# A change to a kernel

A Trainium2 kernel in raw Bass. Each change is traced through the code before it is run; then its result is given, and at the end why.

## The inputs

The reference program's inputs, by name, type and shape:

~~~text
x: float32 [6250, 128]
src: int32 [106250]
dst: int32 [106250]
edge_type_4: int32 [106250]
edge_weight: float32 [106250]
L0_gnn_W: float32 [128, 128]
L0_gnn_b: float32 [128]
L1_gnn_W1: float32 [4, 256, 128]
L1_gnn_b1: float32 [4, 128]
L1_gnn_W2: float32 [4, 128, 128]
L1_gnn_b2: float32 [4, 128]
L1_gnn_W_ih: float32 [384, 128]
L1_gnn_W_hh: float32 [384, 128]
L1_gnn_b_ih: float32 [384]
L1_gnn_b_hh: float32 [384]
~~~

## The kernel

This version passes the check below. Parts that the changes do not touch are left out, as marked.

~~~python
from contextlib import ExitStack
import numpy as np
import concourse.bass as bass
from concourse import mybir
from concourse.alu_op_type import AluOpType as ALU
F32 = mybir.dt.float32
BF16 = mybir.dt.bfloat16
I32 = mybir.dt.int32
ACT = mybir.ActivationFunctionType
AX = mybir.AxisListType.X
P = 128
WIN = 32
GT = 4
PR = 2
GP = GT // PR
NG = 4
UT = GT * NG
CW = 125
# ... lines 19 to 22 left out
def gnn_program(nc, x, src, dst, etype, eweight, W0, b0, W1, b1, W2, b2, Wih, Whh, bih, bhh, out):
    N, D = x.shape
    E = src.shape[0]
    T = W1.shape[0]
    KEYS = WIN * T
    NCH = N // CW
    NTILE = -(-E // P)
    NB = -(-NTILE // UT)
    NT = NB * UT
    NBLK = 4
    PB = NT // PR // NBLK
    NCOL = NT + UT
    NW = -(-N // WIN)
    NPAD = NW * WIN
    LASTB = NPAD - WIN
    PIECES = ((0, 16), (16, 32), (32, NCH))
    NPC = len(PIECES)
    assert NBLK * PB * PR == NT and PB <= P
    assert D == P and KEYS == P and NCH * CW == N and CW <= P
    h0_tab = nc.dram_tensor("h0_tab", [N, D], F32).ap()
    p_tab = nc.dram_tensor("p_tab", [N, T * D], F32).ap()
# ... lines 44 to 49 stand in the diff
    with ExitStack() as ctx:
        def sb(name, shape, dt=F32):
            return ctx.enter_context(nc.sbuf_tensor(name, shape, dt))
        def sem(name):
            return ctx.enter_context(nc.semaphore(name))
        xs = sb("xs", [P, NCH + 1, D + T])
        accs = sb("accs", [P, NPAD * T])
        acc0 = accs[:, 0:NPAD]
        cnt = accs[0:T + 1, NPAD:2 * NPAD]
        A0 = 2 * NPAD
        def tmp(n, dt=F32):
            t = accs[0:PB, A0 + n * ECOL:A0 + (n + 1) * ECOL]
            return (t if dt == F32 else t.bitcast(dt)).rearrange("p (g e) -> p g e", g=NBLK)
        ECOL = NBLK * PR * P
# ... lines 64 to 69 stand in the diff
        src_t = sb("src_t", [P, NCOL], I32)
        src4_t = sb("src4_t", [P, NCOL], I32)
        base_row = sb("base_row", [1, PB * (NBLK + 1)], I32)
        base_f = sb("base_f", [PB, NBLK])
        base_i = sb("base_i", [PB, NBLK + 1], I32)
        oct_f = sb("oct_f", [PB, 4])
        tile_no = sb("tile_no", [PB, NBLK])
        late = sb("late", [PB, NBLK])
        top = sb("top", [PB, NBLK])
        low = sb("low", [PB, NBLK])
        bad = sb("bad", [PB, 5, NBLK])
        badp = sb("badp", [P, 2])
        tiny = sb("tiny", [P, 2])
        part = sb("part", [P, 1])
# ... lines 84 to 86 left out
        ident = sb("ident", [P, P])
        ones = sb("ones", [P, P])
        iota = sb("iota", [P, KEYS])
# ... lines 90 to 95 left out
        whh = sb("whh", [P, 3, D])
        b1r = sb("b1r", [P, T * D])
        bg = sb("bg", [P, 6])
        brz = sb("brz", [P, 2])
# ... lines 100 to 106 stand in the diff
        qwin = sb("qwin", [P, NG, GP, D])
        nodehot = sb("nodehot", [P, NG, GT, WIN])
        nodew = sb("nodew", [P, NG, GT, WIN])
        typew = sb("typew", [P, NG, GT, T + 1])
        stats = sb("stats", [P, 1, 6])
        mv = sb("mv", [P, 2])
        mv2 = sb("mv2", [P, 2, 2])
        sd2 = sb("sd2", [P, 2])
        sd = sb("sd", [P, 1])
        rs = sb("rs", [P, 1])
        st = sb("st", [P, 3, T * D])
        h1b = sb("h1b", [P, 2, CW])
        h1s = h1b[:, 0, :]
        g_more = sb("g_more", [P, 2, GT, D])
        x1s = st[0:CW, 0, 2 * P:3 * P]
        w_raw = qwin[:, :, :, :].rearrange("p a b d -> p (a b) d")[:, 0:7, :]
        zrows = rows[:, 0, :, :].rearrange("p t d -> p (t d)")
        xstats = rows[0:CW, 1, :, :].rearrange("p t d -> p (t d)")[:, 0:NCH * 6].rearrange("p (c k) -> p c k", k=6)
# ... lines 125 to 127 left out
        x_rows = accs[0:CW, 0:LIN].rearrange("p (c d) -> p c d", d=D)
        TG = [(c, min(4, NCH - c)) for c in range(0, NCH, 4)]
        hot_rows = hot[:, :, :, :].rearrange("p a b k -> p a (b k)")
        def table_rows(k):
            m = accs[0:CW, LIN + k * 4 * D:LIN + (k + 1) * 4 * D] if k < len(TG) - 1 else G[0:CW, 0, :, :].rearrange("p t d -> p (t d)")
            return m[:, 0:TG[k][1] * D].rearrange("p (c d) -> p c d", d=D)
        x_lin = x.rearrange("(p c) d -> p c d", p=CW)
        h0_lin = h0_tab.rearrange("(p c) d -> p c d", p=CW)
        x_mod = x.rearrange("(c p) d -> p c d", p=CW)
        HALVES = (slice(0, 112), slice(112, CW))
# ... lines 138 to 144 stand in the diff
        NPAIR = NCH // 2
        NOCT = NT // (NBLK * PR)
        F0 = LIN
        Z0 = F0 + R0 * TO * FW
        assert NOCT == PB and Z0 <= NPAD * T and TO == 2 * GT and NCH == 2 * NPAIR and F0 + (len(TG) - 1) * 4 * D <= A0 and HR * TO * CW <= LIN
        from_t = nodehot[0:CW, :, :, :].rearrange("p a b n -> p (a b n)")[:, 0:NOCT]
        next_t = nodehot[0:CW, :, :, :].rearrange("p a b n -> p (a b n)")[:, NOCT:2 * NOCT]
        def slot0(k):
# ... lines 153 to 158 stand in the diff
        cnt_pair = cntb[0:T, :, :].rearrange("p a n -> p (a n)")
        hot_st = hot[0:CW, :, :, :].rearrange("p a b k -> p a (b k)")
        def p_st(k):
            return (st[0:CW, 1, :], hot_st[:, 0, :])[k]
        def q_st(k):
            return (st[0:CW, 2, :], hot_st[:, 1, :])[k]
        def slot1(k):
            if k < NG:
# ... lines 167 to 176 stand in the diff
        pb = [ctx.enter_context(nc.psum_tensor(f"bank{i}", [P, 512], F32)) for i in range(8)]
# ... lines 178 to 184 stand in the diff
            "swept0 swept1 shift "
            "mid_d mid_a mid_p st_c st_h st_p st_q upd_d upd_a upd_p upd_ld upd_st "
            "iota_set c_var c_sqrt c_nrm c_hT c_h1 c_p c_pe c_q c_qe "
            "u_agg u_aggc u_gate u_rz u_pre u_tanh u_new u_out u_add").split()}
# ... lines 189 to 194 stand in the diff
            def __init__(self, key, names, ahead=1):
                self.sem, self.names, self.m, self.ahead = s[key], names.split(), len(names.split()), ahead
            def start(self, eng):
                eng.sem_inc(self.sem, self.ahead * self.m)
            def at(self, name, c, back=0):
                return c * self.m + ((self.ahead - back) * self.m + self.names.index(name) + 1)
            def wait(self, eng, name, c, back=0):
                eng.wait_ge(self.sem, self.at(name, c, back))
            def done(self, ins):
                ins.then_inc(self.sem, 1)
        MD = Steps("mid_d", "x1 stats mean eps inv twice half rstd h q")
# ... lines 206 to 218 left out
        def bcast(ap, n):
            return ap.unsqueeze(2).to_broadcast([ap.shape[0], ap.shape[1], n])
        def mid(ap, n):
            return ap.unsqueeze(1).to_broadcast([ap.shape[0], n, ap.shape[1]])
        def load_edges(eng, ap, to, pads, ev):
# ... lines 224 to 227 left out
            eng.dma_start(flat[n_full:PB, 0:n_tail], ap[E - n_tail:E].rearrange("(a e) -> a e", a=1)).then_inc(s[ev], 16)
        EDGES_IN = 3 * 16
        EDGE_BANK = (4, 6, 4, 6, 4, 6)
        iota_p = pb[1][:, 0:P]
# ... lines 232 to 235 left out
        def sp_prologue(eng):
# ... lines 237 to 244 left out
            for a, b in PIECES:
                for h in HALVES:
                    eng.dma_start(xs[h, a:b, 0:D], x_mod[h, a:b, :]).then_inc(s["x_again"], 16)
# ... lines 248 to 252 left out
            with nc.allow_non_contiguous_dma(reason="one column of 104 numbers"):
                eng.dma_start(base_tab[0:NT // PR].rearrange("(p g) -> p g", p=PB), base_i[:, 0:NBLK]).then_inc(s["baseout"], 16)
                eng.dma_start(base_tab[NT // PR:].rearrange("(p a) -> p a", a=1), base_i[:, NBLK:]).then_inc(s["baseout"], 16)
# ... lines 256 to 261 left out
        def act_prologue(eng):
            eng.dma_start(w_raw[:, 0, :], W0).then_inc(s["w0_in"], 16)
            eng.dma_start(b0bc[:, :], b0.rearrange("(a d) -> a d", a=1).to_broadcast([P, D])).then_inc(s["bias_in"], 16)
            eng.dma_start(b1r[:, :], b1.rearrange("(a t) d -> a (t d)", a=1).to_broadcast([P, T * D])).then_inc(s["bias_in"], 16)
# ... lines 266 to 273 left out
        def act_w0(eng):
            eng.wait_ge(s["w0_in"], 17)
            eng.activation(w0t[:, :], pb[2][:, 0:D], ACT.Copy).then_inc(s["w0_set"], 1)
        def act_weights(eng):
# ... lines 278 to 280 left out
            eng.activation(bg[:, :], pb[3][:, 384:390], ACT.Copy).then_inc(s["sets"], 1)
# ... lines 282 to 288 left out
        def act_float(eng, k, a, a_i):
            eng.wait_ge(s[k], EDGES_IN)
            eng.activation(a, a_i, ACT.Copy).then_inc(s["floats"], 1)
# ... lines 292 to 295 left out
        def act_edges(eng, arrays):
            for n in arrays:
                to = (src_t, typ_t, rel_t, w_t, src4_t, key_t)[n]
                eng.wait_ge(s["preT"], n + 1)
                b = EDGE_BANK[n]
                half = NT // 2
# ... lines 302 to 306 left out
                ins.then_inc(s["preC"], 1)
        def act_wrap(eng, to, copied):
            eng.wait_ge(s["preC"], copied)
            eng.activation(to[:, NT:], to[:, 0:UT], ACT.Copy).then_inc(s["wrap"], 1)
        def pe_prologue(eng):
            eng.wait_ge(s["const"], 3)
            eng.wait_ge(s["scan"], 1)
            eng.matmul(pb[4][:, 0:1], ones[0:PB, :], badp[0:PB, 0:1], start=True, stop=True).then_inc(s["flagsum"], 1)
            eng.wait_ge(s["oct"], 1)
            eng.matmul(pb[5][:, 0:PB], ones[0:PB, :], oct_d[:, :], start=True, stop=True).then_inc(s["rows_out"], 1)
            eng.wait_ge(s["w0_in"], 16)
            eng.transpose(pb[2][:, 0:D], w_raw[:, 0, :], ident[:, :]).then_inc(s["w0_in"], 1)
        def pe_table(eng):
            def turn(k):
                c, n = TG[k]
                i = next(i for i, (a, b) in enumerate(PIECES) if a <= c < b)
                for q in ("norm0_a", "norm0_d", "norm0_p"):
                    eng.wait_ge(s[q], i + 1)
                if k >= 2:
                    eng.wait_ge(s["tab_c"], k - 1)
                for j in range(n):
                    ins = eng.transpose(pb[k % 2][:, j * CW:(j + 1) * CW], x_rows[:, c + j, :], ident[0:CW, 0:CW])
                ins.then_inc(s["tab_t"], 1)
# ... lines 330 to 343 left out
        def pe_weights(eng):
# ... lines 345 to 351 left out
            eng.transpose(pb[3][:, 384:390], bg_raw, ident[0:6, 0:6]).then_inc(s["wT"], 1)
        def pe_edges(eng, arrays):
            eng.wait_ge(s["prep"], 1)
            for n, (a, k, v) in list(enumerate(((src_a, "floats", 1), (typ_a, "floats", 2), (rel_a, "rel_in", 1),
# ... lines 356 to 359 left out
                if n >= 2:
                    eng.wait_ge(s["preC"], n - 1)
# ... lines 362 to 366 left out
                ins.then_inc(s["preT"], 1)
# ... lines 368 to 380 left out
        def pool_edges(eng):
            eng.memset(xs[:, :, D:D + T], 0.0)
            eng.memset(xs[:, NCH, 0:D], 0.0).then_inc(s["xs_pad"], 1)
        in_order = [0]
        def seq(eng, ins):
            in_order[0] += 1
            ins.then_inc(s["step"], 1)
            eng.wait_ge(s["step"], in_order[0])
        def dve_pads(eng):
            eng.memset(dst_i[LR:PB, :, :], int(FAR)).then_inc(s["pads"], 1)
            eng.memset(src_i[LR:PB, :, :], 0).then_inc(s["pads"], 1)
            eng.memset(typ_i[LR:PB, :, :], 0).then_inc(s["pads"], 1)
            eng.memset(w_a[LR:PB, :, :], 0.0).then_inc(s["pads"], 1)
        def dve_scan(eng):
# ... lines 395 to 412 left out
            eng.tensor_reduce(badp[0:PB, 0:1], bad[:, :, :], mybir.AxisListType.XY, ALU.max).then_inc(s["scan"], 1)
        def dve_octets(eng):
            seq(eng, eng.tensor_scalar(oct_f[:, 2:3], oct_f[:, 1:2], float(CW), None, ALU.mult))
            seq(eng, eng.tensor_tensor(oct_f[:, 3:4], oct_f[:, 0:1], oct_f[:, 2:3], ALU.subtract))
            eng.tensor_scalar(oct_d[:, :], ident[0:PB, 0:PB], oct_f[:, 3:4], None, ALU.mult).then_inc(s["oct"], 1)
        def dve_flag(eng):
# ... lines 419 to 421 left out
            eng.tensor_scalar(badp[:, 1:2], badp[:, 0:1], -1.0, 1.0, ALU.mult, ALU.add).then_inc(s["prep"], 1)
            eng.wait_ge(s["prep"], 2)
            eng.tensor_scalar(base_f[:, :], base_f[:, :], badp[0:PB, 1:2], None, ALU.mult).then_inc(s["prep"], 1)
            seq(eng, eng.tensor_scalar(oct_f[:, 1:3], oct_f[:, 1:3], badp[0:PB, 1:2], None, ALU.mult))
            eng.tensor_copy(base_i[:, NBLK:NBLK + 1], oct_f[:, 1:2]).then_inc(s["prep"], 1)
            eng.wait_ge(s["prep"], 3)
            eng.tensor_copy(base_i[:, 0:NBLK], base_f[:, :]).then_inc(s["prep"], 1)
            eng.tensor_scalar(oct_f[:, 3:4], badp[0:PB, 1:2], float(CW), None, ALU.mult).then_inc(s["rel_go"], 1)
        def dve_masks(eng):
            eng.wait_ge(s["rows_out"], 1)
            eng.tensor_scalar(from_t, pb[5][0:CW, 0:PB], part[0:CW, :], None, ALU.is_le)
            eng.tensor_scalar(next_t, pb[5][0:CW, 0:PB], part[0:CW, :], None, ALU.is_gt).then_inc(s["masks"], 1)
        pool_order = [0]
        def pool_seq(eng, ins):
            pool_order[0] += 1
            ins.then_inc(s["pstep"], 1)
            eng.wait_ge(s["pstep"], pool_order[0])
        def pool_rel(eng):
            eng.wait_ge(s["rel_go"], 1)
            dst_o, rel_o, key_o = (a.rearrange("p g e -> p (g e)") for a in (dst_i, rel_a, key_a))
            pool_seq(eng, eng.tensor_scalar(rel_o, dst_o, oct_f[:, 2:3], None, ALU.subtract))
            pool_seq(eng, eng.tensor_scalar(key_o, rel_o, float(CW) - 0.5, oct_f[:, 3:4], ALU.is_gt, ALU.mult))
            eng.tensor_tensor(rel_o, rel_o, key_o, ALU.subtract).then_inc(s["rel_in"], 1)
        def dve_keys(eng):
            eng.wait_ge(s["rel_in"], 1)
            eng.wait_ge(s["floats"], 2)
# ... lines 448 to 453 stand in the diff
        def ln_dve(eng, S, A, c, src_rows, to):
            var, sq, r = mv[0:CW, 1:2], sd[0:CW, :], rs[0:CW, :]
            apart(eng)
# ... lines 457 to 461 left out
            S.done(eng.tensor_scalar(var, var, EPS, None, ALU.add))
# ... lines 463 to 468 left out
            S.wait(eng, "half", c)
# ... lines 470 to 484 left out
        def dve_variance(eng, b):
# ... lines 486 to 493 left out
            eng.tensor_scalar(va, va, EPS, None, ALU.add).then_inc(s["stats0"], 1)
        def dve_scales(eng, b):
# ... lines 496 to 502 left out
            eng.scalar_tensor_tensor(sh, sh, -1.0, r, ALU.mult, ALU.mult).then_inc(s["stats0"], 1)
            eng.tensor_scalar(q, r, 2.0, None, ALU.mult).then_inc(s["stats0"], 1)
# ... lines 505 to 519 left out
        def dve_table(eng, ks):
            eng.wait_ge(s["bias_in"], 32)
            for k in ks:
                n = TG[k][1]
                eng.wait_ge(s["tab_m"], k + 1)
                eng.tensor_tensor(table_rows(k), pb[2 + k % 2][0:CW, 0:n * D].rearrange("p (c d) -> p c d", d=D),
                                  mid(b0bc[0:CW, :], n), ALU.add).then_inc(s["tab_e"], 1)
# ... lines 527 to 534 left out
        def layer(eng, step, chunk, sweep_start=None, sweep_end=None):
# ... lines 536 to 549 left out
        class Group:
            def __init__(self, j, n, q, ahead=0):
# ... lines 552 to 556 left out
                turn = 1 if q + ahead < NG else 2
# ... lines 558 to 561 left out
        def pairs_in(eng, key, g, back=0, p=0):
            eng.wait_ge(s[key], g.pair + (RING * GP - back * GP + p))
        def bases(eng, pair, many, top=LASTB):
            _, v = nc.values_load_multi_w_load_instructions(
                base_row[0:1, pair:pair + many], engines=[eng.engine], min_val=0, max_val=top,
                skip_runtime_bounds_check_because="they were clamped to this range")
            return v
        def first_rownos(eng, layer_no, table, ev):
            eng.tensor_copy(rowno[:, layer_no, :], table[:, 0:UT]).then_inc(s[ev], NG)
        def next_rownos(eng, layer_no, table, ev, g):
            eng.tensor_copy(rowno[:, layer_no, g.slot * GT:(g.slot + 1) * GT],
                            table[:, bass.ds(g.col + UT, GT)]).then_inc(s[ev], 1)
        def sums_in(eng, key, pairs):
            eng.wait_ge(s[key], pairs + RING * GP)
        def l0_pool(eng):
# ... lines 577 to 584 left out
            eng.memset(accs[:, 0:A0], 0.0).then_inc(s["zero"], 1)
            def step(j, n, q, w, left):
# ... lines 587 to 589 left out
                for t in range(GT):
                    k = g.slot * GT + t
                    eng.indirect_dma_start(G[:, g.slot, t, :], None, h0_tab,
                                           bass.IndirectOffsetOnAxis(rowno[:, 0, k:k + 1], 0)).then_inc(s_g0[g.slot], 16)
            layer(eng, step, lambda c, pairs, k: None, sweep_end=sweep_end)
        def l0_dve(eng):
            eng.sem_inc(s["hot0"], RING)
            eng.sem_inc(s["acc0"], RING * GP)
            MD.start(eng)
            eng.wait_ge(s["x_again"], X_AGAIN)
            eng.wait_ge(s["wrap"], 1)
            first_rownos(eng, 0, src_t, "idx0")
            eng.wait_ge(s["zero"], 1)
            def hots(g):
# ... lines 604 to 607 left out
                eng.tensor_tensor(nodehot[:, g.slot], mid(iota[:, 0:WIN], GT), bcast(rel_t[:, cols], WIN),
                                  ALU.is_equal).then_inc(s["dv0"], 1)
                eng.wait_ge(s["dv0"], g.gi + 1)
                eng.tensor_tensor(nodew[:, g.slot], nodehot[:, g.slot], bcast(w_t[:, cols], WIN),
                                  ALU.mult).then_inc(s["hot0"], 1)
            AHEAD = 2
            def step(j, n, q, w, left):
# ... lines 615 to 620 left out
                for p in range(GP):
# ... lines 622 to 626 left out
                    eng.tensor_tensor(a, o[0:T + 1, 256 + p * WIN:256 + (p + 1) * WIN], a, ALU.add).then_inc(s["acc0"], 1)
# ... lines 628 to 630 left out
            def sweep_end(w):
                eng.wait_ge(s["hot0"], (w + 1) * (NB * NG) + RING)
                eng.tensor_scalar(rel_t[:, :], rel_t[:, :], float(-WIN), None, ALU.add).then_inc(s["shift"], 1)
# ... lines 634 to 758 left out
        def l1_sp(eng):
# ... lines 760 to 770 left out
            def windows(g, w):
                eng.wait_ge(*grp("exp1", g, NG))
                for p in range(GP):
                    b = w * WIN
                    eng.dma_start(qwin[:, g.slot, p, :], q_rows[bass.ds(b * T, KEYS), :]).then_inc(s_q[g.slot], 16)
# ... lines 776 to 783 left out
        def l1_dve(eng):
            eng.sem_inc(s["hot1"], RING)
            eng.sem_inc(s["sum1"], RING)
            eng.sem_inc(s["acc1"], RING * GP)
# ... lines 788 to 791 left out
            eng.wait_ge(s["zeroed"], 1)
            MA.wait(eng, "zero", NCH - 1)
            def hots(g):
                eng.wait_ge(*grp("out1", g, NG))
                eng.tensor_tensor(hot[:, g.slot], mid(iota[:, :], GT), bcast(key_t[:, bass.ds(g.col, GT)], KEYS),
                                  ALU.is_equal).then_inc(s["hot1"], 1)
            def total(g):
                eng.wait_ge(*grp("exp1", g))
                eng.wait_ge(s_g1[g.slot], g.gathered)
                eng.wait_ge(*grp("out1", g, 2))
                eng.tensor_tensor(rows[:, g.two], pb[2 + g.two][:, :].rearrange("p (t d) -> p t d", d=D), G[:, g.slot],
                                  ALU.add).then_inc(s["sum1"], 1)
                next_rownos(eng, 1, src4_t, "idx1", g)
            def step(j, n, q, w, left):
# ... lines 806 to 810 left out
                eng.wait_ge(*grp("out1", g))
                for p in range(GP):
                    pairs_in(eng, "acc1", g, p=p)
                    a = accs[:, bass.ds(w * WIN * T, KEYS)]
                    eng.tensor_tensor(a, pb[4 + g.two][:, p * KEYS:(p + 1) * KEYS], a, ALU.add).then_inc(s["acc1"], 1)
# ... lines 816 to 819 left out
            def sweep_end(w):
                eng.wait_ge(s["hot1"], (w + 1) * (NB * NG) + RING)
                eng.tensor_scalar(key_t[:, :], key_t[:, :], float(-KEYS), None, ALU.add).then_inc(s["shift"], 1)
                eng.wait_ge(s["shift"], w + (1 + NW))
                eng.wait_ge(s["swept1"], w + 1)
            def chunk(c, pairs, k):
                d, n_, z, r, h = gru[:, 4, :], gru[:, 3, :], gru[:, 2, :], gru[:, 1, :], h1s[:, :]
# ... lines 827 to 843 left out
        def l1_act(eng):
            eng.sem_inc(s["tc1"], RING)
# ... lines 846 to 848 left out
            def hot_copy(g):
                eng.wait_ge(*grp("tr1", g))
                eng.wait_ge(*grp("exp1", g, 2))
                eng.activation(hotT[:, g.two, :], pb[g.two][:, :], ACT.Copy).then_inc(s["tc1"], 1)
            def relu(g):
                eng.wait_ge(*grp("sum1", g))
                eng.activation(rows[:, g.two], rows[:, g.two], ACT.Relu).then_inc(s["relu1"], 1)
# ... lines 856 to 880 left out
        def l1_pe(eng):
# ... lines 882 to 888 left out
            def turn(g):
                eng.wait_ge(*grp("hot1", g))
                eng.wait_ge(*grp("tc1", g, 2))
                for t in range(GT):
                    ins = eng.transpose(pb[g.two][:, t * P:(t + 1) * P], hot[:, g.slot, t, :], ident[:, :])
                ins.then_inc(s["tr1"], 1)
            def expand(g):
                eng.wait_ge(*grp("tc1", g))
                eng.wait_ge(s_q[g.slot], g.loaded)
                eng.wait_ge(*grp("sum1", g, 2))
                for t in range(GT):
                    ins = eng.matmul(pb[2 + g.two][:, t * D:(t + 1) * D], hotT[:, g.two, t * P:(t + 1) * P],
                                     qwin[:, g.slot, t // PR, :], start=True, stop=True)
                ins.then_inc(s["exp1"], 1)
            def sums(g):
# ... lines 904 to 909 left out
                ins.then_inc(s["out1"], 1)
# ... lines 911 to 921 left out
            def chunk(c, pairs, k):
# ... lines 923 to 941 left out
                if k == 2:
                    UD.wait(eng, "new", c)
                    UD.wait(eng, "out", c, 1)
                    UP.done(eng.transpose(pb[7][0:CW, 256:256 + D], gru[:, 4, :], ident[:, :]))
            layer(eng, step, chunk, sweep_start)
        def ready(c):
            return NG * (c + LAG)
        def chunk_at(g, after):
            c, r = divmod(g - after, NG)
# ... lines 951 to 957 stand in the diff
            c, r = divmod(o - after - 2 * (LAG + 1), 4)
            return c if r == 0 and 0 <= c < NPAIR else None
        def f0_pool(eng):
            h0_stored(eng)
            eng.wait_ge(s["preT"], 6)
            eng.wait_ge(s["preC"], 1)
            for o in range(NOCT):
                if o >= R0:
                    eng.wait_ge(s["out0"], o - R0 + 1)
                for t in range(TO):
                    k = o * TO + t
                    eng.indirect_dma_start(slot0(o % R0)[:, t, 0:D], None, h0_tab,
                                           bass.IndirectOffsetOnAxis(src_t[:, k:k + 1], 0)).then_inc(s_g0[o % R0], 16)
        def f0_dve(eng):
            eng.wait_ge(s["preC"], 4)
            eng.wait_ge(s["tab_c"], len(TG))
            eng.wait_ge(s["xs_pad"], 1)
            eng.tensor_copy(iota_p, iota[:, :]).then_inc(s["iota_set"], 1)
# ... lines 976 to 978 left out
            def hots(o):
# ... lines 980 to 983 left out
                eng.tensor_tensor(ones_of(o % HR), mid(iota_p[:, 0:CW], TO), bcast(rel_t[:, cols], CW),
                                  ALU.is_equal).then_inc(s["hot0"], 1)
            def variance(p):
                eng.wait_ge(s["acc0"], 4 * p + 2 * (LAG + 1))
# ... lines 988 to 995 left out
                eng.tensor_scalar(var2, var2, EPS, None, ALU.add).then_inc(s["c_var"], 1)
# ... lines 997 to 1009 left out
            def q_out(p):
                eng.wait_ge(s["c_q"], p + 1)
                eng.wait_ge(s["st_q"], p * 32 + 16)
                for k in range(2):
                    ins = eng.tensor_tensor(q_st(k), pb[PQ_BANK[k]][0:CW, :], b1r[0:CW, :], ALU.add)
                ins.then_inc(s["c_qe"], 1)
            def gather_sums(o, b):
                eng.wait_ge(s["out0"], o + 1)
                if o:
                    eng.wait_ge(s["acc0"], o)
                else:
                    eng.wait_ge(s["x_again"], X_AGAIN)
                got = pb[SUM_BANK[o % 4]][0:CW, 0:FW]
                for n, m in ((0, from_t), (1, next_t)):
                    a = xs[0:CW, bass.ds(b + n, 1), :].rearrange("p a f -> p (a f)")
                    ins = eng.scalar_tensor_tensor(a, got, m[:, o:o + 1], a, ALU.mult, ALU.add)
                ins.then_inc(s["acc0"], 1)
# ... lines 1027 to 1039 left out
        def f0_act(eng):
            h0_stored(eng)
            eng.wait_ge(s["preT"], 6)
            ZW = -(-(NPAD * T - Z0) // NPAIR)
            def zero(ap):
                eng.activation(ap, nought[0:ap.shape[0], :].to_broadcast([ap.shape[0], ap.shape[1]]), ACT.Copy).then_inc(s["zeroed"], 1)
            def weigh(o):
                G0 = slot0(o % R0)
                eng.wait_ge(s_g0[o % R0], 16 * TO * (o // R0 + 1))
# ... lines 1049 to 1054 left out
            def hidden(p):
# ... lines 1056 to 1058 left out
                eng.wait_ge(s["st_h"], p * 16 + 16)
                eng.wait_ge(s["st_c"], p * 16 + 16)
                eng.activation(h1_pair, pb[4][:, 0:2 * CW], ACT.Relu, scale=2.0)
                eng.activation(cnt_pair, pb[4][0:T, 256:256 + 2 * CW], ACT.Copy).then_inc(s["c_h1"], 1)
# ... lines 1063 to 1068 stand in the diff
                    ins = eng.activation(p_st(k), pb[PQ_BANK[k]][0:CW, :], ACT.Copy)
                ins.then_inc(s["c_pe"], 1)
            for o in range(-WEIGHED0, STEPS0):
                if o + WEIGHED0 < NOCT:
                    weigh(o + WEIGHED0)
                if (p := pair_at(o, A_HID)) is not None:
                    hidden(p)
                if (p := pair_at(o, D_ROOT)) is not None:
                    root(p)
                if (p := pair_at(o, A_P)) is not None:
# ... lines 1079 to 1081 left out
            eng.wait_ge(s["out0"], NOCT)
            zero(accs[:, 0:HR * TO * CW])
            zero(accs[:, F0:Z0])
        def f0_pe(eng):
            eng.wait_ge(s["preC"], 6)
            eng.wait_ge(s["sets"], 1)
            eng.wait_ge(s["w12_in"], W12_IN)
            def octet(o):
                eng.wait_ge(s["hot0"], o + 1)
                eng.wait_ge(s["dv0"], o + 1)
                if o >= 4:
                    eng.wait_ge(s["acc0"], o - 3)
# ... lines 1094 to 1097 left out
            def turned(p):
                eng.wait_ge(s["c_nrm"], p + 1)
                if p:
                    eng.wait_ge(s["c_h1"], p)
                for k in range(2):
                    eng.transpose(pb[4][:, k * CW:(k + 1) * CW], st[0:CW, 0, k * D:(k + 1) * D], ident[0:CW, 0:CW])
                for k in range(2):
                    ins = eng.transpose(pb[4][0:T, 256 + k * CW:256 + (k + 1) * CW], xs[0:CW, 2 * p + k, D:FW], ident[0:CW, 0:CW])
                ins.then_inc(s["c_hT"], 1)
# ... lines 1107 to 1114 left out
            for o in range(STEPS0):
                if o < NOCT:
                    octet(o)
                if (p := pair_at(o, P_TURN)) is not None:
                    turned(p)
                if (p := pair_at(o, P_Q)) is not None:
                    rows_of(p, w1b, ("c_pe", p + 1), "c_q")
                if (p := pair_at(o, P_P)) is not None:
                    rows_of(p, w1a, ("c_qe", p) if p else None, "c_p")
        def f0_sp(eng):
            c_rows = c_tab.rearrange("(c t) n -> t c n", t=T)
            h_rows = h_tab.rearrange("(c f) n -> f c n", f=P)
            for p in range(NPAIR):
                eng.wait_ge(s["c_h1"], p + 1)
                eng.dma_start(c_rows[:, 2 * p:2 * p + 2, :], cntb[0:T, :, :]).then_inc(s["st_c"], 16)
                eng.dma_start(h_rows[:, 2 * p:2 * p + 2, :], h1b[:, :, :]).then_inc(s["st_h"], 16)
                eng.wait_ge(s["c_pe"], p + 1)
                for k in range(2):
                    c = 2 * p + k
                    eng.dma_start(p_tab[c * CW:(c + 1) * CW, :], p_st(k)).then_inc(s["st_p"], 16)
                eng.wait_ge(s["c_qe"], p + 1)
                for k in range(2):
                    c = 2 * p + k
                    eng.dma_start(q_tab[c * CW:(c + 1) * CW, :], q_st(k)).then_inc(s["st_q"], 16)
        def f1_pool(eng):
            eng.wait_ge(s["out0"], NOCT)
            eng.wait_ge(s["preC"], 5)
            eng.wait_ge(s["st_p"], ALL_STORED)
            for g in range(NGRP):
                if g >= R1:
                    eng.wait_ge(s["sum1"], g - R1 + 1)
                for t in range(GT):
                    k = g * GT + t
                    eng.indirect_dma_start(slot1(g % R1)[:, t, :], None, p_rows,
                                           bass.IndirectOffsetOnAxis(src4_t[:, k:k + 1], 0)).then_inc(s_g1[g % R1], 16)
        def f1_sp(eng):
            for k in ("st_p", "st_q"):
                eng.wait_ge(s[k], ALL_STORED)
            for k in ("st_h", "st_c"):
                eng.wait_ge(s[k], 16 + 16 * NPAIR)
            def windows(g, base):
                if g >= NG:
                    eng.wait_ge(s["exp1"], g - NG + 1)
# ... lines 1158 to 1163 stand in the diff
                eng.dma_start(h1b[:, c % 2, :], h_tab[c * P:(c + 1) * P, :]).then_inc(s_ld[c % 2], 16)
                eng.dma_start(cntb[0:T, c % 2, :], c_tab[c * T:(c + 1) * T, :]).then_inc(s_ld[c % 2], 16)
            def finished(c):
                eng.wait_ge(s["u_add"], c + 1)
                eng.dma_start(out[c * CW:(c + 1) * CW, :], o_st[0:CW, :]).then_inc(s["upd_st"], 16)
            for g in range(-2, STEPS1):
                if g + 2 < NGRP:
# ... lines 1171 to 1179 stand in the diff
            h0_stored(eng)
            dve_gate_bias(eng)
            for k in ("st_p", "st_q"):
                eng.wait_ge(s[k], ALL_STORED)
# ... lines 1184 to 1190 stand in the diff
                eng.wait_ge(s_g1[g % R1], 16 * GT * (g // R1 + 1))
                if g >= 2:
                    eng.wait_ge(s["out1"], g - 1)
                eng.tensor_tensor(rows[:, g % 2], pb[2 + g % 2][:, :].rearrange("p (t d) -> p t d", d=D), slot1(g % R1),
                                  ALU.add).then_inc(s["sum1"], 1)
            d, n_, z, r = gru[:, 4, :], gru[:, 3, :], gru[:, 2, :], gru[:, 1, :]
            def candidate(c):
                eng.wait_ge(s["u_rz"], c + 1)
                if c:
                    eng.wait_ge(s["u_out"], c)
                seq(eng, eng.scalar_tensor_tensor(d, pb[7][:, 128:128 + CW], bg[:, 5:6], r, ALU.add, ALU.mult))
                eng.tensor_tensor(d, pb[7][:, 0:CW], d, ALU.add).then_inc(s["u_pre"], 1)
            def blend(c):
                eng.wait_ge(s["u_tanh"], c + 1)
                seq(eng, eng.tensor_tensor(d, h1b[:, c % 2, :], n_, ALU.subtract))
                seq(eng, eng.tensor_tensor(d, d, z, ALU.mult))
                eng.tensor_tensor(d, d, n_, ALU.add).then_inc(s["u_new"], 1)
# ... lines 1208 to 1244 stand in the diff
            def agg_copy(c):
                eng.wait_ge(s["u_agg"], c + 1)
                if c:
                    eng.wait_ge(s["u_gate"], c)
                eng.activation(gru[:, 0, :], pb[6][:, 0:CW], ACT.Copy).then_inc(s["u_aggc"], 1)
            def gates(c):
                eng.wait_ge(s["u_gate"], c + 1)
                if c:
                    eng.wait_ge(s["u_new"], c)
                eng.activation(gru[:, 1, :], pb[6][:, 128:128 + CW], ACT.Sigmoid, bias=brz[:, 0:1])
                eng.activation(gru[:, 2, :], pb[6][:, 256:256 + CW], ACT.Sigmoid, bias=brz[:, 1:2]).then_inc(s["u_rz"], 1)
            def tanh(c):
                eng.wait_ge(s["u_pre"], c + 1)
# ... lines 1258 to 1292 stand in the diff
                eng.wait_ge(s["relu1"], g + 1)
                if g >= 2:
                    eng.wait_ge(s["acc1"], (g - 1) * GP)
                for t in range(GT):
                    p = t // PR
                    ins = eng.matmul(pb[4 + g % 2][:, p * KEYS:(p + 1) * KEYS], rows[:, g % 2, t, :], hot[:, g % NG, t, :],
                                     start=t % PR == 0, stop=t % PR == PR - 1)
                ins.then_inc(s["out1"], 1)
            agg, d = gru[:, 0, :], gru[:, 4, :]
            def agg_of(c):
                eng.wait_ge(s["acc1"], ready(c) * GP)
                eng.wait_ge(s_ld[c % 2], 32 * (c // 2 + 1))
                if c:
                    eng.wait_ge(s["u_rz"], c)
                keys = accs[:, c * CW * T:(c + 1) * CW * T].rearrange("p (n t) -> p t n", t=T)
                for t in range(T):
                    eng.matmul(pb[6][:, 0:CW], w2[:, t, :], keys[:, t, :], start=(t == 0), stop=False)
                eng.matmul(pb[6][:, 0:CW], b2s[:, :], cntb[0:T, c % 2, :], start=False, stop=True).then_inc(s["u_agg"], 1)
            def gates_of(c):
# ... lines 1312 to 1318 stand in the diff
                    eng.matmul(o, whh[:, k, :], h, start=False, stop=True)
                eng.matmul(pb[7][:, 0:CW], wih[:, 2, :], agg, start=True, stop=True)
# ... lines 1321 to 1340 stand in the diff
            with eng.If(flag):
                for f in general:
                    f(eng)
            with eng.Else():
                for f in fast:
                    f(eng)
        block = ctx.enter_context(nc.Block())
        @block.sync
# ... lines 1349 to 1354 stand in the diff
            act_prologue(eng)
            act_float(eng, "src_in", src_a, src_i)
            act_w0(eng)
# ... lines 1358 to 1432 left out
~~~

## The check

Each version is built for the chip and then run in the instruction-level simulator with its race detector on. The run must end, and the outputs must be finite and agree with the reference within bounds. A version can fail by a data race, a semaphore race, a deadlock, NaN or inf, wrong values, a read of memory that it has not written, or a refusal by the build. The simulator fills memory that was never written with NaN and refuses most reads of bytes that still belong to an earlier tile.

## Change 1, to the kernel above

~~~diff
--- before.py
+++ after.py
@@ -44,6 +44,7 @@
     q_tab = nc.dram_tensor("q_tab", [NPAD, T * D], F32).ap()
     h_tab = nc.dram_tensor("h_tab", [NCH * P, CW], F32).ap()
     c_tab = nc.dram_tensor("c_tab", [NCH * T, CW], F32).ap()
+    key_tab = nc.dram_tensor("key_tab", [NT * P], BF16).ap()
     base_tab = nc.dram_tensor("base_tab", [PB * (NBLK + 1)], I32).ap()
     p_rows = p_tab.rearrange("n (t d) -> (n t) d", t=T)
     q_rows = q_tab.rearrange("n (t d) -> (n t) d", t=T)
@@ -64,6 +65,7 @@
         assert A0 + 10 * ECOL <= NPAD * T
         dst_i, src_i, typ_i = tmp(0, I32), tmp(1, I32), tmp(2, I32)
         w_a, src_a, typ_a, rel_a, key_a, src4_a, cap_a = (tmp(n) for n in range(3, 10))
+        HT = 3
         edge0 = sb("edge0", [P, 3 * NT])
         rel_t, typ_t, w_t = (edge0[:, k * NT:(k + 1) * NT] for k in range(3))
         key_t = sb("key_t", [P, NT])
@@ -100,7 +102,7 @@
         G = sb("G", [P, NG, GT, D])
         rowno = sb("rowno", [P, 2, UT], I32)
         hot = sb("hot", [P, NG, GT, KEYS])
-        hotT = sb("hotT", [P, 2, GT * P])
+        hotT = sb("hotT", [P, HT, GT * P])
         bg_raw = hotT[0:6, 0, 0:D]
         oct_d = hotT[0:PB, 1, 0:PB]
         rows = sb("rows", [P, 2, GT, D])
@@ -138,7 +140,7 @@
         cntb = sb("cntb", [T + 1, 2, CW])
         g_cnt = cntb[:, 0, :]
         NGRP = NT // GT
-        R0, R1 = 6, 12
+        R0, R1 = 6, 10
         FW = D + T
         HR = 4
         TO = NBLK * PR
@@ -153,6 +155,9 @@
             return accs[:, F0 + k * TO * FW:F0 + (k + 1) * TO * FW].rearrange("p (t f) -> p t f", f=FW)
         def ones_of(k):
             return accs[:, k * TO * CW:(k + 1) * TO * CW].rearrange("p (t n) -> p t n", n=CW)
+        K16 = A0 + 10 * ECOL
+        key16 = accs[0:PB, K16:K16 + ECOL // 2].bitcast(BF16)
+        key_rows = [a[:, :, :, :].rearrange("p a b n -> p (a b n)").bitcast(BF16) for a in (nodew, nodehot)]
         stats2 = sb("stats2", [P, 2, 6])
         rs2 = sb("rs2", [P, 2])
         h1_pair = h1b[:, :, :].rearrange("p a n -> p (a n)")
@@ -167,10 +172,7 @@
                 return G[:, k]
             if k < 2 * NG:
                 return edge0[:, (k - NG) * GT * D:(k - NG + 1) * GT * D].rearrange("p (t d) -> p t d", d=D)
-            if k < 2 * NG + 2:
-                return g_more[:, k - 2 * NG]
-            whole = (nodehot, nodew)[k - 2 * NG - 2][:, :, :, :].rearrange("p a b n -> p (a b n)")
-            return whole.rearrange("p (t d) -> p t d", d=D)
+            return g_more[:, k - 2 * NG]
         stf = st[:, :, :].rearrange("p a b -> p (a b)")
         gru = stf[:, 0:5 * CW].rearrange("p (a b) -> p a b", a=5)
         o_st = stf[:, 2 * T * D:2 * T * D + D]
@@ -178,7 +180,7 @@
         s = {n: sem("s_" + n) for n in (
             "dst_in src_in typ_in w_in w0_in w0_set bias_in wload w12_in pads const qpad zero wT sets "
             "step scan flagsum oct rows_out masks prep baseout basein "
-            "rel_go pstep floats rel_in keys_in preT preC wrap x_again "
+            "rel_go pstep floats rel_in keys_in key16_in key_st preT preC wrap x_again "
             "stats0 sqrt0 norm0_a norm0_d norm0_p zeroed xs_pad tab tab_t tab_c tab_m tab_e "
             "idx0 dv0 hot0 out0 acc0 "
             "idx1 hot1 tr1 tc1 exp1 sum1 relu1 out1 acc1 "
@@ -189,6 +191,7 @@
         s_x = [sem(f"s_x{i}") for i in range(NPC)]
         s_g0 = [sem(f"s_gather0_{q}") for q in range(R0)]
         s_g1 = [sem(f"s_gather1_{q}") for q in range(R1)]
+        s_k = [sem(f"s_keys{q}") for q in range(2)]
         s_ld = [sem(f"s_ld{q}") for q in range(2)]
         s_q = [sem(f"s_qwin{q}") for q in range(NG)]
         class Steps:
@@ -448,6 +451,8 @@
             eng.scalar_tensor_tensor(src4_a, src_a, float(T), typ_a, ALU.mult, ALU.add).then_inc(s["keys_in"], 1)
             seq(eng, eng.tensor_tensor(cap_a, dst_i, bcast(base_f[:, :], PR * P), ALU.subtract))
             eng.scalar_tensor_tensor(key_a, cap_a, float(T), typ_a, ALU.mult, ALU.add).then_inc(s["keys_in"], 1)
+            eng.scalar_tensor_tensor(key16.rearrange("p (g e) -> p g e", g=NBLK), cap_a, float(T), typ_a,
+                                     ALU.mult, ALU.add).then_inc(s["key16_in"], 1)
         def dve_gate_bias(eng):
             eng.wait_ge(s["sets"], 1)
             eng.tensor_tensor(brz[:, :], bg[:, 0:2], bg[:, 3:5], ALU.add)
@@ -951,7 +956,8 @@
             c -= LAG
             return c if r == 0 and 0 <= c < NCH else None
         STEPS0 = NOCT + 6
-        STEPS1 = NGRP + 6
+        STEPS1 = NGRP + 11
+        U_AGG, U_AGGC, U_GATE, U_RZ, U_PRE, U_TANH, U_NEW, U_OUT, U_ADD, U_ST = 1, 1, 3, 3, 5, 5, 7, 8, 9, 10
         SEEN0, WEIGHED0 = 3, 1
         D_VAR, D_ROOT, D_NRM, P_TURN, A_HID, P_P, A_P, P_Q, D_Q = 0, 0, 1, 1, 2, 3, 3, 4, 5
         def pair_at(o, after):
@@ -1063,6 +1069,8 @@
             def p_out(p):
                 eng.wait_ge(s["c_p"], p + 1)
                 eng.wait_ge(s["st_p"], p * 32 + 16)
+                if p == 0:
+                    eng.wait_ge(s["key_st"], 16)
                 part_c = accs[:, Z0 + p * ZW:min(Z0 + (p + 1) * ZW, NPAD * T)]
                 eng.activation(part_c, nought[:, :].to_broadcast([P, part_c.shape[1]]), ACT.Copy)
                 for k in range(2):
@@ -1158,6 +1166,15 @@
                 for p in range(GP):
                     b = base[g % 2 * GP + p]
                     eng.dma_start(qwin[:, g % NG, p, :], q_rows[bass.ds(b * T, KEYS), :]).then_inc(s_q[g % NG], 16)
+            def keys_of(o):
+                if o >= 2:
+                    eng.wait_ge(s["hot1"], 2 * o - 2)
+                row = key_tab[o * TO * P:(o + 1) * TO * P].rearrange("(a e) -> a e", a=1)
+                eng.dma_start(key_rows[o % 2], row.to_broadcast([P, TO * P])).then_inc(s_k[o % 2], 16)
+            eng.wait_ge(s["key_st"], 16)
+            eng.wait_ge(s["acc0"], NOCT)
+            keys_of(0)
+            keys_of(1)
             def node_rows(c):
                 if c >= 2:
                     eng.wait_ge(s["u_new"], c - 1)
@@ -1171,9 +1188,11 @@
                     if g % 2 == 0:
                         base = bases(eng, (g + 2) * GP, 2 * GP)
                     windows(g + 2, base)
+                if g >= 0 and g % 2 == 1 and (g + 1) // 2 + 1 < NOCT:
+                    keys_of((g + 1) // 2 + 1)
                 if (c := chunk_at(g, -2)) is not None:
                     node_rows(c)
-                if (c := chunk_at(g, 5)) is not None:
+                if (c := chunk_at(g, U_ST)) is not None:
                     finished(c)
             eng.wait_ge(s["upd_st"], 16 * NCH + 16)
         def f1_dve(eng):
@@ -1184,7 +1203,12 @@
             def hots(g):
                 if g >= NG:
                     eng.wait_ge(s["out1"], g - NG + 1)
-                eng.tensor_tensor(hot[:, g % NG], mid(iota_p, GT), bcast(key_t[:, g * GT:(g + 1) * GT], KEYS),
+                eng.tensor_tensor(hot[:, g % NG], mid(iota_p, GT), bcast(key_t[:, g * GT:(g + 1) * GT], KEYS), ALU.is_equal)
+                o, half = divmod(g, 2)
+                eng.wait_ge(s_k[o % 2], 16 * (o // 2 + 1))
+                if g >= HT:
+                    eng.wait_ge(s["exp1"], g - HT + 1)
+                eng.tensor_scalar(hotT[:, g % HT, :], key_rows[o % 2][:, half * GT * P:(half + 1) * GT * P], part[:, :], None,
                                   ALU.is_equal).then_inc(s["hot1"], 1)
             def total(g):
                 eng.wait_ge(s["exp1"], g + 1)
@@ -1208,37 +1232,35 @@
             def add_x(c):
                 eng.wait_ge(s["u_out"], c + 1)
                 eng.wait_ge(s["upd_st"], c * 16 + 16)
-                eng.tensor_tensor(o_st[0:CW, :], pb[7][0:CW, 256:256 + D], xs[0:CW, c, 0:D], ALU.add).then_inc(s["u_add"], 1)
+                eng.tensor_tensor(o_st[0:CW, :], pb[0][0:CW, 0:D], xs[0:CW, c, 0:D], ALU.add).then_inc(s["u_add"], 1)
+            def add_up(g):
+                if g == 0:
+                    eng.wait_ge(s["zeroed"], 3)
+                    eng.wait_ge(s["c_pe"], NPAIR)
+                if g % NG == 0:
+                    base[:] = bases(eng, g * GP, NG * GP)
+                eng.wait_ge(s["out1"], g + 1)
+                for p in range(GP):
+                    if g or p:
+                        eng.wait_ge(s["acc1"], g * GP + p)
+                    a = accs[:, bass.ds(base[g % NG * GP + p] * T, KEYS)]
+                    eng.tensor_tensor(a, pb[4 + g % 2][:, p * KEYS:(p + 1) * KEYS], a, ALU.add).then_inc(s["acc1"], 1)
+            base = []
             for g in range(-3, STEPS1):
+                if 0 <= g + 1 < NGRP:
+                    total(g + 1)
                 if g + 3 < NGRP:
                     hots(g + 3)
-                if 0 <= g + 1 < NGRP:
-                    total(g + 1)
-                if (c := chunk_at(g, 4)) is not None:
+                if 0 <= g - 1 < NGRP:
+                    add_up(g - 1)
+                if (c := chunk_at(g, U_ADD)) is not None:
                     add_x(c)
-                if (c := chunk_at(g, 2)) is not None:
+                if (c := chunk_at(g, U_PRE)) is not None:
                     candidate(c)
-                if (c := chunk_at(g, 3)) is not None:
+                if (c := chunk_at(g, U_NEW)) is not None:
                     blend(c)
-                if 0 <= g < NGRP:
-                    if g == 0:
-                        eng.wait_ge(s["zeroed"], 3)
-                        eng.wait_ge(s["c_pe"], NPAIR)
-                    if g % NG == 0:
-                        base = bases(eng, g * GP, NG * GP)
-                    eng.wait_ge(s["out1"], g + 1)
-                    for p in range(GP):
-                        if g or p:
-                            eng.wait_ge(s["acc1"], g * GP + p)
-                        a = accs[:, bass.ds(base[g % NG * GP + p] * T, KEYS)]
-                        eng.tensor_tensor(a, pb[4 + g % 2][:, p * KEYS:(p + 1) * KEYS], a, ALU.add).then_inc(s["acc1"], 1)
         def f1_act(eng):
             eng.activation(tiny[:, 1:2], tiny[:, 0:1], ACT.Sigmoid)
-            def hot_copy(g):
-                eng.wait_ge(s["tr1"], g + 1)
-                if g >= 2:
-                    eng.wait_ge(s["exp1"], g - 1)
-                eng.activation(hotT[:, g % 2, :], pb[0][:, :], ACT.Copy).then_inc(s["tc1"], 1)
             def relu(g):
                 eng.wait_ge(s["sum1"], g + 1)
                 eng.activation(rows[:, g % 2], rows[:, g % 2], ACT.Relu).then_inc(s["relu1"], 1)
@@ -1258,35 +1280,26 @@
                 if c:
                     eng.wait_ge(s["u_new"], c)
                 eng.activation(gru[:, 3, :], gru[:, 4, :], ACT.Tanh, bias=bg[:, 2:3]).then_inc(s["u_tanh"], 1)
-            for g in range(-2, STEPS1):
-                if g + 2 < NGRP:
-                    hot_copy(g + 2)
-                if 0 <= g < NGRP:
-                    relu(g)
-                if (c := chunk_at(g, 0)) is not None:
+            for g in range(-1, STEPS1):
+                if g + 1 < NGRP:
+                    relu(g + 1)
+                if (c := chunk_at(g, U_TANH)) is not None:
+                    tanh(c)
+                if (c := chunk_at(g, U_AGGC)) is not None:
                     agg_copy(c)
-                if (c := chunk_at(g, 1)) is not None:
+                if (c := chunk_at(g, U_RZ)) is not None:
                     gates(c)
-                if (c := chunk_at(g, 2)) is not None:
-                    tanh(c)
         def f1_pe(eng):
             eng.wait_ge(s["acc0"], NOCT)
             for k in ("c_h1", "c_pe", "c_qe"):
                 eng.wait_ge(s[k], NPAIR)
-            def turn(g):
+            def expand(g):
                 eng.wait_ge(s["hot1"], g + 1)
-                if g >= 1:
-                    eng.wait_ge(s["tc1"], g)
-                for t in range(GT):
-                    ins = eng.transpose(pb[0][:, t * P:(t + 1) * P], hot[:, g % NG, t, :], ident[:, :])
-                ins.then_inc(s["tr1"], 1)
-            def expand(g):
-                eng.wait_ge(s["tc1"], g + 1)
                 eng.wait_ge(s_q[g % NG], 16 * GP * (g // NG + 1))
                 if g >= 2:
                     eng.wait_ge(s["sum1"], g - 1)
                 for t in range(GT):
-                    ins = eng.matmul(pb[2 + g % 2][:, t * D:(t + 1) * D], hotT[:, g % 2, t * P:(t + 1) * P],
+                    ins = eng.matmul(pb[2 + g % 2][:, t * D:(t + 1) * D], hotT[:, g % HT, t * P:(t + 1) * P],
                                      qwin[:, g % NG, t // PR, :], start=True, stop=True)
                 ins.then_inc(s["exp1"], 1)
             def sums(g):
@@ -1312,7 +1325,7 @@
                 h = h1b[:, c % 2, :]
                 eng.wait_ge(s["u_aggc"], c + 1)
                 if c:
-                    eng.wait_ge(s["u_add"], c)
+                    eng.wait_ge(s["u_pre"], c)
                 for k in range(2):
                     o = pb[6][:, 128 * (k + 1):128 * (k + 1) + CW]
                     eng.matmul(o, wih[:, k, :], agg, start=True, stop=False)
@@ -1321,20 +1334,20 @@
                 eng.matmul(pb[7][:, 128:128 + CW], whh[:, 2, :], h, start=True, stop=True).then_inc(s["u_gate"], 1)
             def turned(c):
                 eng.wait_ge(s["u_new"], c + 1)
-                eng.transpose(pb[7][0:CW, 256:256 + D], d, ident[:, :]).then_inc(s["u_out"], 1)
-            for g in range(-3, STEPS1):
-                if g + 3 < NGRP:
-                    turn(g + 3)
-                if 0 <= g + 2 < NGRP:
+                if c:
+                    eng.wait_ge(s["u_add"], c)
+                eng.transpose(pb[0][0:CW, 0:D], d, ident[:, :]).then_inc(s["u_out"], 1)
+            for g in range(-2, STEPS1):
+                if g + 2 < NGRP:
                     expand(g + 2)
                 if 0 <= g < NGRP:
                     sums(g)
-                if (c := chunk_at(g, 0)) is not None:
+                if (c := chunk_at(g, U_OUT)) is not None:
+                    turned(c)
+                if (c := chunk_at(g, U_AGG)) is not None:
                     agg_of(c)
-                if (c := chunk_at(g, 1)) is not None:
+                if (c := chunk_at(g, U_GATE)) is not None:
                     gates_of(c)
-                if (c := chunk_at(g, 3)) is not None:
-                    turned(c)
         def choose(eng, general, fast):
             eng.wait_ge(s["prep"], 1)
             flag = nc.values_load(flag_i[0:1, 0:1], engines=[eng.engine], min_val=0, max_val=1)
@@ -1349,6 +1362,8 @@
         def _(eng):
             sp_prologue(eng)
             sp_store_h0(eng)
+            eng.wait_ge(s["key16_in"], 1)
+            eng.dma_start(key_tab.rearrange("(p e) -> p e", p=PB), key16).then_inc(s["key_st"], 16)
             choose(eng, [l0_sp, l1_sp], [f0_sp, f1_sp])
         @block.scalar
         def _(eng):
~~~

### Trace

1. Hunks in order.
   - `key_tab`: new DRAM tensor, NT*P bf16. `HT = 3`: hotT grows from 2 to 3 slots. `R1` 12 → 10; slot1 no longer uses nodehot/nodew.
   - `key16`: bf16 view of accs at A0+10*ECOL. `key_rows`: bf16 views of nodew, nodehot.
   - Semaphores key16_in, key_st, s_k[0..1].
   - dve_keys writes key16. STEPS1 becomes NGRP+11, with new offsets U_*. p_out waits for key_st.
   - f1_sp: `keys_of`, and the output store moves to U_ST.
   - f1_dve: hots also builds hotT; add_x reads pb[0]; add_up moves one step later; the loop is reordered.
   - f1_act loses hot_copy. f1_pe loses turn; turned writes pb[0]; gates_of waits for u_pre.
   - SP stores key16 before choose.

2. Shapes. The column comment says 104 numbers, and `base_i[:, NBLK:]` has PB rows, so PB = NOCT = 104, NT = 832, NGRP = 208 and ECOL = 1024. T = 4 from KEYS = 32*T = 128. edge0 then has 2496 words, enough for the four 512-word slots of slot1. key16 is [104, 1024] bf16, or 512 words. key_tab has 832*128 = 106496 elements = 104*1024, which matches. Nodew has 4*4*32 = 512 fp32 words, hence 1024 bf16 = TO*P. Matches.

3. Does the bf16 key lose accuracy? Keys 0..127 are exact in bf16, and rounding is monotone, so a larger key never falls below 128. The values compared with `part` stay right. The [PB, (g e)] row is one octet of eight tiles, and `key_tab[o*TO*P:...]` takes that octet. Half h takes four tiles, in the order of key_t's columns.

4. Is key16 overwritten before its store? In the fast path the zeroing from Z0 in p_out waits for `key_st` at p == 0, and later parts follow on the same engine. The SP store itself waits for `key16_in`. The general path's zeroing lines are left out, so nothing is settled there.

5. Does keys_of overwrite from_t/next_t in nodehot? The lines `eng.wait_ge(s["acc0"], NOCT)` and, before it, ALL_STORED for st_p and st_q stand in front of keys_of(0). gather_sums, the reader, is finished by then.

6. hotT reuse: hots(3) writes slot 0 after exp1 >= 1, so expand(0) is done; hots(207) waits for exp1 >= 205, so expand(204) is done, and both are slot 0. hot reuse waits for out1 >= g-3. The first tensor_tensor carries no increment, but the next VectorE instruction does. The Trainium skill's PSUM page states that the VectorE queue is strict FIFO and that engine-attached updates fire on completion, so sums on PE sees hot through that increment.

7. PSUM banks in f1. pb[7]: gates_of(c) waits for u_pre >= c, after candidate(c-1) has read both parts. pb[6]: agg_of(c) waits for u_rz >= c, and gates_of(c) for u_aggc >= c+1. pb[0]: turned(c) waits for u_add >= c, after add_x(c-1); iota_p sits in pb[1]. No unordered pair appears.

8. Removed waits: tr1 and tc1 go with their only users. candidate(c) still waits for u_out >= c, which covers turned(c-1) reading d. tanh(c) and gates(c) wait for u_new >= c.

9. Do the new waits form a cycle? The queues must be run step by step. SP, within one step g, in order: windows(g+2); if g is odd, keys_of((g+1)//2+1); node_rows at offset -2; finished. Before the loop keys_of(0) and keys_of(1) are issued. Then g=1 issues octet 2, g=3 issues octet 3, g=5 issues octet 4.
   DVE, within step g: total(g+1), hots(g+3), add_up(g-1), add_x, candidate, blend.

10. node_rows(c) runs at `chunk_at(g, -2)`, so g = 4(c+LAG) - 2. Call it G; it is even. For c >= 2 it holds SP on `eng.wait_ge(s["u_new"], c - 1)`, which needs blend(c-2). That blend is at `chunk_at(g, U_NEW)` with U_NEW = 7: g = 4(c-2+LAG) + 7 = 4(c+LAG) - 1 = G+1. Before the change the offset was 3, giving G-3, well behind.

11. Can DVE finish step G+1 while SP is held in step G? total(G+2) needs expand(G+2), whose windows(G+2) were issued in SP step G before node_rows. That one passes. hots(G+4) needs octet (G+4)//2 = G/2+2 through `eng.wait_ge(s_k[o % 2], 16 * (o // 2 + 1))`. The last odd SP step was G-1, which issued octet G/2+1. Octet G/2+2 is issued at step G+1, since (G+2)//2+1 = G/2+2. It sits behind the held node_rows.

12. Could an older increment satisfy that wait? With o = G/2+2, the same slot has received octets up to o-2, giving 16*(o//2); the wait asks for 16 more. No. Could blend come first? In the DVE loop `hots(g + 3)` stands before `blend(c)`, and the wait blocks the queue.
    With trial LAG = 4 and c = 2: G = 22. SP at g=21 has issued octet 12, then holds at g=22 on u_new >= 1. DVE at g=23 runs hots(26), octet 13, slot 1, needing s_k[1] >= 112. Octets 1,3,..,11 give 96. blend(0) is at g = 4*4+7 = 23, after it. Both stop for ever. The result does not depend on LAG while G+4 < 208; its value is not printed, but c = 2 is the third chunk of dozens and is well inside the groups.

13. Remaining places. STEPS1: the old last offset 5 fitted NGRP+6 and offset 10 fits NGRP+11. ACT: tanh at 5 comes before agg_copy at offset 1 of the next chunk in the same step, and blend(c-1) at 7 serves gates(c) at 3; neither adds a cycle. hotT's third slot adds 2048 bytes per partition; the whole total cannot be formed from the printed lines.

14. Weighing. Dtypes, aliases and banks close on printed waits. The general path's zeroing against the key16 store is open but unseen. The cycle of steps 9 to 12 is certain on every schedule of the fast path: SP holds in node_rows(2) for blend(0), and DVE holds in hots(G+4) for the key rows that SP has yet to issue. The forecast is a deadlock.

Verdict before the run: it deadlocks (chance of passing: 4 in 100).

### Result

The version deadlocked.

~~~text
DeadlockException: Deadlock detected!
simulate(): machine quiescent with 5 timeline(s) still parked — deadlock:
  Core 0: DVE waits for SP, SP waits for DVE.
  The program has branches, so an instruction said to be still to come may never run.
  Core 0: DVE is stuck at I-18131 (EventSemaphore, just before kernel.py:1211): s_keys1 (Sem215) is 80 and must be >= 96. SP I-1008 (DMACopy, kernel.py:1173) would add 16, but comes 6 instructions after I-990, where SP is stuck; 46 more instructions would add to it.
  Core 0: SP is stuck at I-990 (DMACopy, kernel.py:1181): s_u_new (Sem192) is 0 and must be >= 1. DVE I-18155 (TensorTensor, kernel.py:1231) would add 1, but comes 9 instructions after I-18131, where DVE is stuck; 49 more instructions would add to it.
  Core 0: PL is stuck at I-27946 (RegisterMove, just before kernel.py:1156): s_sum1 (Sem157) is 21 and must be >= 22. DVE I-18159 (TensorTensor, kernel.py:1218) would add 1, but comes 11 instructions after I-18131, where DVE is stuck; 186 more instructions would add to it.
  Core 0: ACT is stuck at I-6718 (EventSemaphore, just before kernel.py:1276): s_u_gate (Sem188) is 1 and must be >= 2. PE I-10167 (Matmult, kernel.py:1334) would add 1, but comes 16 instructions after I-10149, where PE is stuck; 48 more instructions would add to it.
  Core 0: PE is stuck at I-10149 (EventSemaphore, just before kernel.py:1302): s_qwin1 (Sem219) is 160 and must be >= 192. SP I-999 (DMACopy, kernel.py:1168) would add 16, but comes 3 instructions after I-990, where SP is stuck; 93 more instructions would add to it.
~~~

## Trying a fix

Steps 9 to 12 found this cycle. DVE's `s_keys1` 80 below 96 is octet 11, needed by `hots(22)` at step 19; SP's `s_u_new` 0 below 1 is `node_rows(2)` at step 18. Moving `node_rows` to offset -1 puts it behind that step's `keys_of`.

~~~diff
--- before.py
+++ after.py
@@ -1191,5 +1191,5 @@
                 if g >= 0 and g % 2 == 1 and (g + 1) // 2 + 1 < NOCT:
                     keys_of((g + 1) // 2 + 1)
-                if (c := chunk_at(g, -2)) is not None:
+                if (c := chunk_at(g, -1)) is not None:
                     node_rows(c)
                 if (c := chunk_at(g, U_ST)) is not None:
~~~

With G as in step 10, SP now holds at G+1 after issuing octet G/2+2 and windows(G+3). DVE step G+1 needs that octet and expansions up to G+2, so `blend(c-2)` can run. `agg_of(c)` still comes two steps after the load, at G+3. `finished` at offset 10 needs only `add_x` at 9, whose keys precede it. A race hidden behind the deadlock remains the main risk. Chance of passing: 85 in 100.

The patched version passed the check.

The run confirms that one step later for `node_rows` cures the cycle and that no hidden race shows in the check; the patched version was not run on a chip. It gives up one step of load lead: `agg_of(c)` "still comes two steps after the load", but the failing version had three, from G to G+3. Issuing that octet one step earlier, ahead of `node_rows`, would by the code be another place to mend; that was not run.

## Why change 1 failed

The deciding rule comes from the code: each queue runs its waits in order, so a DMA placed behind a held wait cannot release the queue that it is held for. Before the change `blend(c-2)` ran at G-3, before SP's step G, and `hots` had no wait of its own on a DMA that SP issues. A chip should hang too (not run): the Trainium skill's page "Debugging Trainium Hangs" lists unsatisfiable semaphore waits among the usual causes.

The trace in hindsight. The forecast was right. Steps 9 to 12 decided it. Step 12's LAG = 4 was a marked trial; the message gives LAG = 3, so G = 18. Its argument independent of LAG holds. One step is false and another, step 4, is false in part. Step 8: "tr1 and tc1 go with their only users"; `l1_pe` and `l1_act` still use both, and only the fast path loses them. Step 4 says that the general path's zeroing lines are left out, but one is printed: `eng.memset(accs[:, 0:A0], 0.0)` in `l0_pool` ends at A0, below `key16`, and cannot touch it. The zeroing above A0 is not printed, so that part stays open to a reader of the code. The stopped run tested the findings on buffers and banks in steps 5 to 7 only up to the point where it stopped; the patched version leaves those waits as they are and passes.

To carry over. When instructions in a software pipeline are moved to other steps, or waits are added to them, recompute for each in-order queue the step of every producer it waits on, and check whether that producer sits behind a wait for something the held queue, here the DMA issuer, has yet to issue.
